# A change to a kernel

A Trainium2 kernel in raw Bass. Each change is traced through the code before it is run; then its result is given, and at the end why.

## The inputs

From the reference program:

~~~python
kernel_name = 'mk_gnn_resnorm_d4_gnn_r8_887f20'
~~~

The reference program's inputs, by name, type and shape:

~~~text
x: float32 [1250, 1024]
src: int32 [21250]
dst: int32 [21250]
L0_gnn_qmask: float32 [50, 60, 2]
L0_gnn_W1: float32 [1024, 512]
L0_gnn_b1: float32 [512]
L0_gnn_gate_w: float32 [4, 1024, 1]
L0_gnn_gate_b: float32 [4, 1]
L1_gnn_W_self0: float32 [1024, 1024]
L1_gnn_W_neigh0: float32 [1024, 1024]
L1_gnn_b0: float32 [1024]
L1_gnn_W_self1: float32 [1024, 1024]
L1_gnn_W_neigh1: float32 [1024, 1024]
L1_gnn_b1: float32 [1024]
L2_gnn_W: float32 [1024, 1024]
L2_gnn_a: float32 [1, 2048]
L3_gnn_W: float32 [1024, 1024]
L3_gnn_b: float32 [1024]
~~~

## The kernel

This version passes the check below. Parts that the changes do not touch are left out, as marked.

~~~python
import numpy as np
import concourse.bass as bass
from concourse import mybir
from contextlib import ExitStack
from dataclasses import dataclass
from itertools import accumulate
N, D, E = 1250, 1024, 21250
T = 125
NT = N // T
NC = E // T
HW = 512
PER = E // N
MARGIN = 250
RING = 8
BATCH = 10
HEAD = 4
# ... lines 17 to 22 stand in the diff
KEYS = 42 * NT
WIN = [(max(0, (T * c - MARGIN) // PER), min(N - 1, (T * c + T - 1 + MARGIN) // PER)) for c in range(NC)]
SPAN = [[b for b in range(NB) if BLOCK[b][0] <= hi and lo < BLOCK[b][1]] for lo, hi in WIN]
C_FIRST = [min(c for c in range(NC) if b in SPAN[c]) for b in range(NB)]
C_LAST = [max(c for c in range(NC) if b in SPAN[c]) for b in range(NB)]
X0_AT = [2 * k for k in range(8)]
X_FROM = 16
X_UNITS = 64
X_AT = [X_FROM + u * (NC - X_FROM) // X_UNITS for u in range(X_UNITS)]
X_END = [X_AT[8 * n + 7] for n in range(8)]
@dataclass
class Job:
    kind: str
    d: int = 0
    half: int = 0
# ... lines 38 to 40 left out
class Waiter:
    def __init__(self, eng):
        self.eng, self.seen = eng, {}
    def wait_ge(self, sem, v):
        if v > self.seen.get(id(sem), 0):
            self.eng.wait_ge(sem, v)
            self.seen[id(sem)] = v
# ... lines 48 to 68 left out
JOBS = schedule()
NJ = len(JOBS)
def numbered(*kinds):
    at = [j for j, job in enumerate(JOBS) if job.kind in kinds]
    return at, {j: i for i, j in enumerate(at)}
XJ, XI = numbered("x1", "z", "self")
MJ, MI = numbered("gate", "mean", "att", "kept", "loop")
# ... lines 76 to 79 left out
for _j, _job in enumerate(JOBS):
    if _job.w >= 0:
        LAST_X[_job.w] = _j
FIRST_X = {h: next(j for j, job in enumerate(JOBS) if job.w == h) for h in LAST_X}
NH = len(LAST_X)
def finishes(j):
    job = JOBS[j]
    if job.kind == "gate" and job.layer == 3:
        return 0
    if job.layer == 2 and job.second and job.half == 1:
        return 1
    if job.kind == "kept":
        return 2
    if job.kind == "loop" and job.half == 1:
        return 3
    return None
FJ = [j for j in range(NJ) if finishes(j) is not None]
FI = {j: i for i, j in enumerate(FJ)}
PJ = [j for j, job in enumerate(JOBS) if job.kind in ("gate", "att", "kept", "loop") or job.second]
PI = {j: i for i, j in enumerate(PJ)}
# ... lines 100 to 117 left out
def m_done(j):
    return MCUM[MI[j]]
def z_generation(job):
    if job.kind == "gate":
        return job.layer
    if job.layer in (1, 2):
        return 4 + 2 * (job.layer - 1) + job.half
    return (8 if job.layer == 3 else 10) + job.half
def z_index(job):
    if job.kind == "x1":
        return job.d
    return NT * z_generation(job) + job.d
# ... lines 130 to 132 left out
for _j, _job in enumerate(JOBS):
# ... lines 134 to 139 left out
ATT = [_j for _j, _job in enumerate(JOBS) if _job.kind == "att"]
# ... lines 141 to 156 left out
for _h in range(1, NH):
# ... lines 158 to 161 left out
    elif FIRST_X[_h] - _f <= 5:
# ... lines 163 to 165 left out
        if _slabs[_ring:]:
            SLAB_AT.setdefault(_f + 1, []).extend(_slabs[_ring:])
            LAST_SLABS.add(_f + 1)
# ... lines 169 to 173 left out
def banks():
    idle, had, held, bank, before = list(range(6)), [None] * 6, {}, {}, {}
    for j, job in enumerate(JOBS):
        if job.kind == "x1":
            b = 4 + j % 2
            bank[j], before[j], had[b] = b, had[b], j
            continue
        b = idle.pop(0)
        bank[j], before[j] = b, had[b]
        had[b] = j
        if job.kind in ("mean", "self"):
            other = held.pop(job.d, None)
            if other is None:
                held[job.d] = j
            else:
                idle += [bank[other], b] if JOBS[other].kind == "mean" else [b, bank[other]]
                had[bank[other]] = had[b] = j
        else:
            idle.append(b)
    return bank, before
BANK, BEFORE = banks()
PARTNER = {}
for _j, _job in enumerate(JOBS):
    if _job.second:
        PARTNER[_j] = next(i for i, o in enumerate(JOBS) if o.kind in ("mean", "self") and o.kind != _job.kind
                           and (o.d, o.half, o.layer) == (_job.d, _job.half, _job.layer))
W2_AT = {}
for _j, _job in enumerate(JOBS):
    if _job.layer == 1 and _job.half == 0 and (_job.kind == "self" or (_job.kind == "z" and _job.d > 3)):
        W2_AT[_j] = len(W2_AT)
def r_uses():
    of, by, n = {}, {}, 0
    for j, job in enumerate(JOBS):
# ... lines 207 to 213 left out
R_OF, R_BY = r_uses()
# ... lines 215 to 218 left out
def tail_groups():
    of, all_ = {}, [6 + i % 2 for i in range(3 * NT + 1)]
    amid = {}
    for j, job in enumerate(JOBS):
        f = finishes(j)
        if j and finishes(j - 1) == 1:
# ... lines 225 to 232 left out
        elif job.layer == 2 and job.second and job.half == 0 and job.d < 4:
# ... lines 234 to 247 left out
def tail_turn(j):
    return j + 3 + (finishes(j) == 1 and JOBS[j].d >= NT - 2)
TAIL_AT = {}
for _j in range(NT - 3, NJ):
    TAIL_AT.setdefault(tail_turn(_j), []).append(_j)
AMID_AT = {tail_turn(j) + 1: j for j in AMID}
TAIL_FIRST = {j for j in FJ if finishes(j) == 1 or finishes(j) == 0 and j + 3 < LAST_GATE}
def same_bank_before(i):
    return next((k for k in range(i - 1, -1, -1) if GROUP_BANK[k] == GROUP_BANK[i]), None)
STORES = [j for j in range(NJ) if any(w not in ("row", "rows", "wc") for _, w, _ in GROUPS[j])]
WC_GROUPS = [i for j in range(NJ) for i, w, _ in GROUPS[j] if w == "wc"]
STORE = {j: i for i, j in enumerate(STORES)}
def gnn_program(nc, xT, x, es, ed, win, W1, b1, gw, gb, Ws0, Wn0, b0, Ws1, Wn1, bb1, W2, a2, W3, b3, out):
# ... lines 261 to 272 left out
    yl_d = dram("yl_d", (NT, 128, HW), f32)
    ul_d = dram("ul_d", (NT, 128, HW), f32)
    m_d = dram("m_d", (NT, 128, NT * T), f32)
    WHALF = [W1]
    for wn, wsf in ((Wn0, Ws0), (Wn1, Ws1)):
        for f in range(2):
            WHALF += [wn[:, f * HW:(f + 1) * HW], wsf[:, f * HW:(f + 1) * HW]]
    for w in (W2, W3):
        WHALF += [w[:, f * HW:(f + 1) * HW] for f in range(2)]
    COLS3 = ((0, 4), (4, 8), (8, 10))
    ctx = ExitStack()
    with ctx:
        def sb(name, shape, dt, c=None):
            return (c or ctx).enter_context(nc.sbuf_tensor(name, shape, dt))
        def sem(name):
            return ctx.enter_context(nc.semaphore(name))
        te, ve, ac, po, sy = nc.tensor, nc.vector, nc.scalar, nc.gpsimd, nc.sync
        wh = [sb(f"wh{i}", [128, HW], fr) for i in range(NSLOT)]
        wl = [sb(f"wl{i}", [128, HW], fr) for i in range(NSLOT)]
        ws = [sb(f"ws{i}", [128, HW], f32) for i in range(2)]
        xs = [sb(f"xs{i}", [128, 8, T], f32) for i in range(2)]
        xh = [sb(f"xh{i}", [128, 8, T], fr) for i in range(2)]
        XL = [sb(f"xl{i}", [128, 2 * HW], fr) for i in range(2)]
# ... lines 296 to 298 left out
        half = sb("half", [128, 2 * NT], f32)
        DEG = sb("DEG", [T, NT], f32)
        DEG3 = sb("DEG3", [T, NT, 3], f32)
        DD, DR, DT = (sb(f"DD{i}", [T, 2, NT], f32) for i in range(3))
        DIS, D3 = DR[:, 0, :], DR[:, 1, :]
        DEGI = sb("DEGI", [T, NT], f32)
        sm = sb("sm", [128, 16], f32)
        flags = sb("flags", [1, 2], i32)
        WC = sb("WC", [128, 2, 8], f32)
        WP = sb("WP", [128, 2, 2, 8], f32)
        GB = sb("GB", [128, 4], f32)
# ... lines 310 to 315 stand in the diff
        Zl = sb("Zl", [T, NT, HW], fr)
        GF = sb("G", [128, NT, HW], f32)
        G = GF[0:T, :, :]
        GW = sb("GW", [128, 2, D], f32)
        B = sb("B", [128, HW], f32)
        GSF = sb("GSF", [128, D], bf)
        GS, GS2 = GSF[0:T, :], GSF[:, 0:HW]
        Mh = [sb("Mh0", [T, NT, T], fr)]
        Ml = [sb("Ml0", [T, NT, T], fr)]
        TF = [sb(f"Tt{i}", [128, NT * T], f32) for i in range(2)]
# ... lines 326 to 339 left out
        zz = sb("zz", [128, HW], bf, ca)
# ... lines 341 to 345 left out
        Mh += [sb(f"Mh{i}", [T, NT, T], fr) for i in (1, 2)]
        Ml += [sb(f"Ml{i}", [T, NT, T], fr) for i in (1, 2)]
        RF = [sb(f"R{i}", [128, HW], f32) for i in range(4)]
        UF = [sb(f"U{i}", [128, HW], f32) for i in range(2)]
        R, U = [r[0:T, :] for r in RF], [u[0:T, :] for u in UF]
# ... lines 351 to 357 left out
        ZB = [(wh[n][0:T, :], wl[n][0:T, :]) for n in range(NSLOT)] + [(t[0:T, 0:HW], t[0:T, HW:2 * HW]) for t in XL]
        STG = [ws[0][:], ws[1][:]] + [TF[i // 2][:, (i % 2) * HW:(i % 2) * HW + HW] for i in range(4)] + [u[:] for u in UF] + \
            [GW[:, 1, f * HW:(f + 1) * HW] for f in range(2)] + [XB[:, f * HW:(f + 1) * HW] for f in range(2)]
        d_edge, d_gb, d_b = sem("d_edge"), sem("d_gb"), sem("d_b")
        d_stage = [sem(f"d_stage{i}") for i in range(12)]
        d_xs = [sem(f"d_xs{i}") for i in range(2)]
        d_ar = [sem(f"d_ar{i}") for i in range(2)]
        d_t = [sem(f"d_t{i}") for i in range(2)]
        d_m = [sem(f"d_m{i}") for i in range(3)]
        d_r = [sem(f"d_r{i}") for i in range(4)]
        d_gw = [sem(f"d_gw{i}") for i in range(2)]
        d_yl = [sem(f"d_yl{i}") for i in range(2)]
        d_ul = [sem(f"d_ul{i}") for i in range(2)]
        d_a = [sem(f"d_a{i}") for i in range(2)]
        d_at = [sem(f"d_at{i}") for i in range(2)]
        d_xt = [sem(f"d_xt{i}") for i in range(2)]
        d_xo = [sem(f"d_xo{i}") for i in range(2)]
        d_ol = [sem(f"d_ol{i}") for i in range(2)]
        d_or = [sem(f"d_or{i}") for i in range(2)]
        s_pad, s_p, s_zz = sem("s_pad"), sem("s_p"), sem("s_zz")
        s_pool0, s_flag, s_a16, s_ok, s_ol, s_ch, s_ev = (sem(n) for n in (
            "s_pool0", "s_flag", "s_a16", "s_ok", "s_ol", "s_ch", "s_ev"))
        s_deg, s_rstd = sem("s_deg"), sem("s_rstd")
        s_xh, s_xl, s_wh, s_wl = (sem(n) for n in ("s_xh", "s_xl", "s_wh", "s_wl"))
        s_tanh, s_sum, s_leak, s_exp, s_mul = (sem(n) for n in ("s_tanh", "s_sum", "s_leak", "s_exp", "s_mul"))
        s_mh, s_ml, s_half, s_diag = (sem(n) for n in ("s_mh", "s_ml", "s_half", "s_diag"))
        s_mm, s_ms, s_tt, s_te = (sem(n) for n in ("s_mm", "s_ms", "s_tt", "s_te"))
        s_zh, s_zl, s_g, s_post, s_pq = (sem(n) for n in ("s_zh", "s_zl", "s_g", "s_post", "s_pq"))
# ... lines 386 to 391 stand in the diff
        def chain(e, ins):
            own[e] += 1
            ins.then_inc(s_own[e], 1)
        def t_release(q, j):
            if j is None:
                return
            q.wait_ge(s_ml, m_done(j))
            if JOBS[j].kind == "att":
                q.wait_ge(s_half, JOBS[j].d + 1)
# ... lines 401 to 404 left out
        def r_release(q, i):
# ... lines 406 to 412 left out
            elif finishes(j) == 3:
                for i in range(2):
                    q.wait_ge(d_or[i], 16 * (JOBS[j].d + 1))
            elif finishes(j) is not None:
                q.wait_ge(s_xo, FI[j] + 1)
            else:
                q.wait_ge(s_post, PI[j] + 1)
        def r_landed(q, i):
            q.wait_ge(d_r[i % 4], 16 * (i // 4 + 1))
# ... lines 422 to 432 left out
        def z_tile(z):
            g, n = divmod(z, NT)
            return (ZB if g in (1, 3) else ZA)[n]
# ... lines 436 to 438 left out
        def x_stored(q, j):
            i = FI[j]
            q.wait_ge(d_xo[i % 2], 16 * (i // 2 + 1))
        def bank_free(q, j):
            o = BEFORE[j]
            if o is None:
                return
            if JOBS[o].kind == "x1":
                q.wait_ge(s_g, JOBS[o].d + 1)
            elif JOBS[o].kind == "z":
                q.wait_ge(s_zl, z_index(JOBS[o]) + 1)
            else:
                q.wait_ge(s_post, PI[o] + 1)
# ... lines 452 to 474 left out
        def u_free(q, j):
            prev = [o for o in PJ if o < j and (JOBS[o].kind in ("att", "kept", "loop") or JOBS[o].second)]
            if len(prev) < 2:
                for g in range(8, 16):
                    if staging(g) > 5:
                        slab_split(q, g)
            for o in prev[-2:]:
                if JOBS[o].layer == 1 and (o != prev[-1] or JOBS[j].layer != 1):
                    q.wait_ge(s_tt, GROUPS[o][-1][0] + 1)
                q.wait_ge(s_post, PI[o] + 1)
        def sync_program(_):
# ... lines 486 to 490 left out
            def load_bias(src, last):
                if last is not None:
                    q.wait_ge(s_post, PI[last] + 1)
                sy.dma_start(B[:], src.rearrange("(o c) -> o c", o=1).partition_broadcast(128)
                             .rearrange("p o c -> p (o c)")).then_inc(d_b, 16)
            def load_gate(k):
# ... lines 497 to 499 left out
                if k >= 2:
                    q.wait_ge(s_zl, NT)
                    if k == 3:
                        q.wait_ge(s_post, PI[J0[1]])
# ... lines 504 to 508 left out
            def load(j):
# ... lines 510 to 543 left out
                if i >= 2:
# ... lines 545 to 547 left out
                    else:
                        q.wait_ge(s_ml, m_done(o))
# ... lines 550 to 558 left out
            def late(j):
                job = JOBS[j]
                if j == LAST_GATE + 2:
                    q.wait_ge(s_post, PI[J0[3]])
# ... lines 563 to 565 left out
                if j in W2_AT:
# ... lines 567 to 569 left out
                    sy.dma_start(RF[i % 4][:], W2[k * 128:(k + 1) * 128, h * HW:(h + 1) * HW]).then_inc(d_r[i % 4], 16)
# ... lines 571 to 649 left out
        def tensor_program(_):
            q = Waiter(te)
            big = {}
# ... lines 653 to 725 left out
            def build():
# ... lines 727 to 729 left out
                te.matmul(bank[7][0:1, 0:1], sm[0:T, 1:2], ones[0:T, 0:1], start=True, stop=True).then_inc(s_row, 1)
# ... lines 731 to 734 left out
                with nc.body("pe_chunks", valid_engines=[te.engine]):
                    for c in range(NC):
                        if c == NC - HINT:
                            hint = te.mark_branch_hint_location()
# ... lines 739 to 750 left out
                    te.br("pe_counted").branch_hint(hint)
                after, q.seen = q.seen, before
                with nc.body("pe_general", valid_engines=[te.engine]):
                    te.sem_inc(gP, 1)
                    for t in range(NT):
                        for b in range(3 * t, 3 * t + 3):
                            zeroed(b, False)
                            w = NT * (BLOCK[b][1] - BLOCK[b][0])
                            with te.Fori(0, NC) as c:
                                te.wait_ge(gS, 2)
                                te.sem_clear(gS)
                                te.matmul(bank[b % 4][0:T, 0:w], oL[0][:, 0, 0:T], oK[0][:, 0:w], start=False,
# ... lines 763 to 771 left out
                    te.br("pe_counted")
# ... lines 773 to 780 left out
            def m_product(j):
                job, i = JOBS[j], MI[j] % 3
                o = bank[BANK[j]][0:T, :]
                z = NT * z_generation(job)
                bank_free(q, j)
                full = job.kind in ("gate", "att", "kept")
                order = LAST_ORDER if j == LAST_GATE else range(NT)
                for n, s in enumerate(order):
                    part = m_done(j) - (j in MSPLIT and s < blocks_of(j, EARLY).stop)
                    zh, zl = z_tile(z + s)
                    q.wait_ge(s_mh, part)
                    q.wait_ge(s_zh, z + s + 1)
                    q.wait_ge(s_zl, z + s + 1)
                    te.matmul(o, Mh[i][:, s, :], zh, start=(n == 0), stop=False)
                    if full:
                        te.matmul(o, Mh[i][:, s, :], zl, start=False, stop=False)
                        q.wait_ge(s_ml, part)
                        m = te.matmul(o, Ml[i][:, s, :], zh, start=False, stop=(n == NT - 1))
                    else:
                        if s == NT - 1:
                            q.wait_ge(s_ml, part)
                            with te.If(big["v"] > 0):
                                for r in range(NT):
                                    te.matmul(o, Ml[i][:, r, :], z_tile(z + r)[0], start=False, stop=False)
                        m = te.matmul(o, Mh[i][:, s, :], zl, start=False, stop=(s == NT - 1))
                    if j == LAST_GATE and n < NT - 1:
                        m.then_inc(s_ms, 1)
# ... lines 808 to 813 stand in the diff
                if d >= 2:
                    q.wait_ge(s_rs, d - 1)
                q.wait_ge(s_te, 3 * NT + 1 + len(AMID) + sum(1 for o in range(j) for _ in GROUPS[o]))
                for c in range(2):
                    m = te.matmul(bank[6 + d % 2][0:T, 0:1], GW[0:T, d % 2, c * T:(c + 1) * T], ones[0:T, 0:1],
                                  start=(c == 0), stop=(c == 1))
                m.then_inc(s_row, 1)
            def tail(j):
                job = JOBS[j]
                f = finishes(j)
                n = 0
                for i, what, b in GROUPS[j]:
# ... lines 826 to 828 left out
                    if f == 2:
                        q.wait_ge(s_post, PI[next(o for o in PJ if JOBS[o].kind == "att" and JOBS[o].d == NT - 1)] + 1)
# ... lines 831 to 834 left out
                    if what == "row":
                        q.wait_ge(s_post, PI[j] + 1)
                        col = PQ[(job.layer + 1) % 2][0]
                        te.transpose(bank[b][0:T, 0:T], col[:, job.d:job.d + 1].to_broadcast([T, T]), ident[0:T, 0:T]) \
                            .then_inc(s_tt, 1)
                        continue
                    if what == "wc":
                        q.wait_ge(s_wc, 1)
                        a, g = divmod(job.d, 2)
                        for k in range(4):
                            m = te.transpose(bank[b][:, k * 128:(k + 1) * 128],
# ... lines 846 to 848 left out
                    if what == "h":
                        q.wait_ge(s_relu, NT * job.half + job.d + 1)
                        src = U[job.d % 2]
                    else:
                        q.wait_ge(s_xo, FI[j] + 1)
                        src = XO[FI[j] % 2]
                    for k in range(4):
                        m = te.transpose(bank[b][:, k * T:(k + 1) * T], src[:, (4 * n + k) * 128:(4 * n + k + 1) * 128],
                                         ident[0:T, 0:T])
                    n += 1
                    m.then_inc(s_tt, 1)
            build()
            for j in range(NT - 1, NJ + 3):
                if j == J0[0]:
                    q.wait_ge(s_ev, NB)
                if j < NJ:
                    if JOBS[j].kind in ("x1", "z", "self"):
                        x_product(j)
# ... lines 867 to 873 stand in the diff
                    q.wait_ge(s_flag, 3)
                    q.wait_ge(s_g, NT)
                    te.matmul(bank[5][0:1, 0:1], sm[0:T, 3:4], ones[0:T, 0:1], start=True, stop=True).then_inc(s_row, 1)
                if j == J0[0] + 4:
                    q.wait_ge(s_flag, 4)
                    big["v"] = te.value_load(flags[0:1, 1:2], min_val=0, max_val=T)
        def scalar_program(_):
            q = Waiter(ac)
            def slab(g):
# ... lines 883 to 889 left out
            def first(j):
# ... lines 891 to 898 left out
                i = MI[j]
# ... lines 900 to 907 left out
                else:
                    a = AI[j]
                    q.wait_ge(d_ar[a % 2], 16 * (a // 2 + 1))
                    if job.kind == "loop":
                        q.wait_ge(s_diag, NT * job.half + job.d + 1)
                    src = Ar[a % 2]
                ac.copy(Mh[i % 3][:], src[:]).then_inc(s_mh, 1)
            def first_part(j, part):
                blocks = blocks_of(j, part)
                if MI[j] >= 3:
                    q.wait_ge(s_mm, MJ[MI[j] - 3] + 1)
                q.wait_ge(s_mul, mul_done(j) if part else mul_early(j))
                ac.copy(Mh[MI[j] % 3][:, blocks, :], Tt[t_slot(j)][:, blocks, :]).then_inc(s_mh, 1)
# ... lines 921 to 953 left out
            def z_upper(i, n, src, scale):
                if scale is None:
                    ac.copy(z_tile(i)[0], src).then_inc(s_zh, 1)
                else:
                    ac.activation(z_tile(i)[0], src, ACT.Copy, scale=scale[:, n:n + 1]).then_inc(s_zh, 1)
            def post(j):
# ... lines 960 to 970 left out
                elif job.layer == 1 and job.second:
                    q.wait_ge(s_post, PI[j] + 1)
                    ac.activation(U[d % 2], U[d % 2], ACT.Relu).then_inc(s_relu, 1)
                elif job.kind in ("att", "kept"):
# ... lines 975 to 978 left out
                    ac.activation(U[0], p, ACT.Relu, scale=RS[:, d:d + 1]).then_inc(s_elu, 1)
                    ac.activation(U[1], p, ACT.Exp, scale=RS[:, d:d + 1]).then_inc(s_elu, 1)
            def apply(j):
# ... lines 982 to 990 left out
                q.wait_ge(s_rstd, i + 1)
# ... lines 992 to 1004 left out
                ac.activation(X[:, HW:D], right, ACT.Identity, bias=m[:, 5:6], scale=m[:, 3:4]).then_inc(s_xo, 1)
                q.wait_ge(s_own["a"], own["a"])
                q.wait_ge(s_xo, i + 1)
                ac.dma_start(x_d[f][JOBS[j].d], XF[i % 2][:]).then_inc(d_xo[i % 2], 16)
            def result(j):
# ... lines 1010 to 1012 left out
                q.wait_ge(s_rstd, FI[j] + 1)
                ac.activation(G[:, d, :], G[:, d, :], ACT.Identity, bias=mv[:, d, 5:6], scale=mv[:, d, 3:4]) \
                    .then_inc(s_xo, 1)
                q.wait_ge(s_xo, FI[j] + 1)
                o = out[d * T:(d + 1) * T, 0:HW]
                ac.dma_start(o[0:120, :], G[0:120, d, :]).then_inc(d_ol[0], 16)
                ac.dma_start(o[120:T, :], G[120:T, d, :]).then_inc(d_ol[1], 16)
            def tail(j):
# ... lines 1021 to 1023 left out
                for i, what, b in GROUPS[j]:
                    q.wait_ge(s_tt, i + 1)
                    if what == "wc":
                        a, g = divmod(job.d, 2)
                        q.wait_ge(s_w2, 16)
                        ac.copy(GW[:, a, g * HW:(g + 1) * HW], bank[b][:]).then_inc(s_te, 1)
# ... lines 1030 to 1051 left out
            def attention_row(j):
# ... lines 1053 to 1056 left out
                ac.copy(PB[:, JOBS[AMID_AT[j]].d, :], bank[b][0:T, 0:T]).then_inc(s_te, 1)
# ... lines 1058 to 1169 left out
        def vector_program(_):
            q = Waiter(ve)
            big = {}
            def mine():
                q.wait_ge(s_own["v"], own["v"])
# ... lines 1175 to 1178 left out
            def second(j):
# ... lines 1180 to 1190 left out
                q.wait_ge(s_mh, m_done(j))
                if job.kind in ("mean", "loop"):
                    M = Ar[AI[j] % 2]
                    with ve.If(big["v"] > 0):
                        ve.tensor_tensor(Ml[i % 3][:], M[:], Mh[i % 3][:].bitcast(f32), ALU.subtract).then_inc(s_ml, 1)
                    with ve.Else():
                        ve.sem_inc(s_ml, 1)
                else:
                    M = Tt[t_slot(j)]
                    ve.tensor_tensor(Ml[i % 3][:], M[:], Mh[i % 3][:].bitcast(f32), ALU.subtract).then_inc(s_ml, 1)
            def second_part(j, part):
                i, blocks = MI[j], blocks_of(j, part)
                q.wait_ge(s_mh, m_done(j) - (part == EARLY))
                ve.tensor_tensor(Ml[i % 3][:, blocks, :], Tt[t_slot(j)][:, blocks, :],
                                 Mh[i % 3][:, blocks, :].bitcast(f32), ALU.subtract).then_inc(s_ml, 1)
            def times(j, part=None):
# ... lines 1207 to 1209 left out
                if job.kind == "gate":
                    q.wait_ge(s_tanh, e_early(j) if part == EARLY else e_done(j))
                    ve.tensor_tensor(t[:, blocks, :], t[:, blocks, :], Ar[a % 2][:, blocks, :], ALU.mult).then_inc(s_mul, 1)
                else:
                    q.wait_ge(s_exp, job.d + 1)
                    ve.scalar_tensor_tensor(t, t, FMAX, Ar[a % 2][:], ALU.min, ALU.mult).then_inc(s_mul, 1)
            def edge(j):
# ... lines 1217 to 1219 left out
                elif job.kind == "loop":
                    a = AI[j]
                    q.wait_ge(d_ar[a % 2], 16 * (a // 2 + 1))
                    ve.tensor_tensor(Ar[a % 2][:, job.d, :], Ar[a % 2][:, job.d, :], ident[0:T, 0:T], ALU.add) \
                        .then_inc(s_diag, 1)
            def leak(j):
                t = Tt[t_slot(j)]
                q.wait_ge(s_sum, JOBS[j].d + 1)
                ve.scalar_tensor_tensor(t, t, 0.1, t, ALU.mult, ALU.max).then_inc(s_leak, 1)
            def row_scale(j):
                d = JOBS[j].d
                q.wait_ge(s_row, 2 + d + 1)
                chain("v", ve.tensor_scalar(RS[:, d:d + 1], bank[6 + d % 2][0:T, 0:1], 1e-5, None, ALU.add))
                mine()
# ... lines 1234 to 1240 left out
            def z_lower(i, n, src, scale):
                zh, zl = z_tile(i)
                q.wait_ge(s_zh, i + 1)
                if scale is None:
                    ve.tensor_tensor(zl, src, zh.bitcast(f32), ALU.subtract).then_inc(s_zl, 1)
                else:
                    ve.scalar_tensor_tensor(zl, src, scale[:, n:n + 1], zh.bitcast(f32), ALU.mult,
                                            ALU.subtract).then_inc(s_zl, 1)
            def gates(i, src, slot, last):
                n = i % NT
                mine()
                if i:
                    q.wait_ge(s_q, i)
                ve.tensor_tensor_reduce(out=GS[:, 0:HW], in0=src, in1=GW[0:T, slot, HW:D], scale=1.0, scalar=0.0,
                                        op0=ALU.mult, op1=ALU.add, accum_out=PQ[slot][1][:, n:n + 1]).then_inc(s_q, 1)
                q.wait_ge(s_q, i + 1)
                ins = ve.tensor_tensor_reduce(out=GS[:, 0:HW], in0=src, in1=GW[0:T, slot, 0:HW], scale=1.0, scalar=0.0,
                                              op0=ALU.mult, op1=ALU.add, accum_out=PQ[slot][0][:, n:n + 1])
                ins.then_inc(last, 1)
            def stats_left(j, left):
                i, d = FI[j], JOBS[j].d
                if i >= NT:
                    q.wait_ge(s_rstd, i - NT + 1)
                mine()
                chain("v", ve.bn_stats(st[:, d, 0:6], left))
            def stats(j, right):
                i, d = FI[j], JOBS[j].d
                m = mv[:, d, :]
                if i >= NT:
                    q.wait_ge(s_xo, i - NT + 1)
                mine()
                chain("v", ve.bn_stats(st[:, d, 6:12], right))
                mine()
                chain("v", ve.bn_aggr(m[:, 0:2], st[:, d, :]))
                mine()
                ve.tensor_scalar(m[:, 2:3], m[:, 1:2], 1e-5, None, ALU.add).then_inc(s_post, 1)
            def apply_right(j):
# ... lines 1278 to 1283 stand in the diff
                i, d = FI[j], JOBS[j].d
                q.wait_ge(s_xo, i + 1)
                q.wait_ge(s_te, WC_GROUPS[-1] + 1)
                if d:
                    q.wait_ge(s_pq, d)
                mine()
                chain("v", ve.tensor_tensor_reduce(out=GS[:], in0=XO[i % 2][:], in1=GW[0:T, 0, :], scale=1.0, scalar=0.0,
                                                   op0=ALU.mult, op1=ALU.add, accum_out=PQ[0][1][:, d:d + 1]))
                mine()
                ve.tensor_tensor_reduce(out=GS[:], in0=XO[i % 2][:], in1=GW[0:T, 1, :], scale=1.0, scalar=0.0,
                                        op0=ALU.mult, op1=ALU.add, accum_out=PQ[0][0][:, d:d + 1]).then_inc(s_pq, 1)
            def post(j):
                job = JOBS[j]
                d = job.d
                p = bank[BANK[j]][0:T, :]
                if job.kind == "x1":
                    z_lower(d, d, G[:, d, :], DIS)
                elif job.kind == "z":
                    z_lower(z_index(job), d, p, D3 if job.layer == 4 else None)
                elif job.kind == "gate":
# ... lines 1304 to 1307 left out
                    ve.scalar_tensor_tensor(G[:, d, :], p, DIS[:, d:d + 1], G[:, d, :], ALU.mult, ALU.add).then_inc(s_g, 1)
                    q.wait_ge(s_g, NT * (k + 1) + d + 1)
                    if k < 3:
                        q.wait_ge(d_gw[(k + 1) % 2], 16 * ((k + 1) // 2 + 1))
                        if PI[j]:
                            q.wait_ge(s_post, PI[j])
                        i = NT * (k + 1) + d
                        gates(i, G[:, d, :], (k + 1) % 2, s_post)
                        z_lower(i, d, G[:, d, :], DIS)
                    else:
                        r = R_OF[j][0]
                        r_landed(q, r)
                        stats_left(j, R[r % 4])
                        stats(j, G[:, d, :])
                elif job.kind in ("mean", "self"):
                    if not job.second:
                        return
                    if finishes(j) is not None:
                        stats_left(j, G[:, d, :])
                    q.wait_ge(s_mm, j + 1)
                    pa, ps = (j, PARTNER[j]) if job.kind == "mean" else (PARTNER[j], j)
                    pa, ps = bank[BANK[pa]][0:T, :], bank[BANK[ps]][0:T, :]
                    q.wait_ge(d_b, 16 * (2 + 2 * (job.layer - 1) + job.half))
                    u = U[d % 2]
                    u_free(q, j)
                    chain("v", ve.scalar_tensor_tensor(u, pa, DEGI[:, d:d + 1], B[0:T, :], ALU.mult, ALU.add))
                    mine()
                    if job.layer == 1:
                        ve.tensor_tensor(u, u, ps, ALU.add).then_inc(s_post, 1)
                        return
                    chain("v", ve.tensor_tensor(u, u, ps, ALU.add))
                    r = R_OF[j][0]
                    r_landed(q, r)
                    mine()
                    if job.half == 0:
                        ve.tensor_tensor(G[:, d, :], u, R[r % 4], ALU.add).then_inc(s_post, 1)
                    else:
                        chain("v", ve.tensor_tensor(R[r % 4], u, R[r % 4], ALU.add))
                        stats(j, R[r % 4])
                elif job.kind in ("att", "kept"):
                    f = job.half
                    if f:
                        stats_left(j, G[:, d, :])
                    q.wait_ge(s_elu, 2 * (NT * f + d) + 2)
                    chain("v", ve.scalar_tensor_tensor(U[0], U[1], 1.0, U[0], ALU.min, ALU.add))
                    r = R_OF[j][0]
                    r_landed(q, r)
                    mine()
                    o = G[:, d, :] if f == 0 else R[r % 4]
                    ins = ve.scalar_tensor_tensor(o, U[0], -1.0, R[r % 4], ALU.add, ALU.add)
                    if f == 0:
                        ins.then_inc(s_post, 1)
                    else:
                        chain("v", ins)
# ... lines 1362 to 1371 stand in the diff
                    r = R_OF[j][0]
                    r_landed(q, r)
                    mine()
                    o = G[:, d, :] if f == 0 else R[r % 4]
# ... lines 1376 to 1381 stand in the diff
            def w2_step(j):
                g, r = W2_AT[j], R_OF[j][0]
                h, k = divmod(g, 8)
                r_landed(q, r)
                if g:
                    q.wait_ge(s_w2, g)
                for i in range(2):
                    q.wait_ge(d_gw[i], 16 * 3)
                    mine()
                    ins = ve.tensor_tensor_reduce(out=GS2[:], in0=RF[r % 4][:], in1=GW[:, i, h * HW:(h + 1) * HW], scale=1.0, scalar=0.0,
                                                  op0=ALU.mult, op1=ALU.add, accum_out=WP[:, h, i, k:k + 1])
                    if i == 0:
                        chain("v", ins)
                    else:
                        ins.then_inc(s_w2, 1)
                if g == 15:
                    q.wait_ge(s_w2, g + 1)
                    mine()
                    ve.tensor_tensor(WC[:], WP[:, 0, :, :], WP[:, 1, :, :], ALU.add).then_inc(s_wc, 1)
            def x1_post(d):
                q.wait_ge(s_mm, d + 1)
                q.wait_ge(d_b, 16)
# ... lines 1404 to 1407 left out
                ve.tensor_tensor(G[:, d, :], bank[BANK[d]][0:T, :], B[0:T, :], ALU.add).then_inc(s_g, 1)
                q.wait_ge(s_g, d + 1)
                gates(d, G[:, d, :], 0, s_p)
            def large():
                mine()
                chain("v", ve.reduce_max(sm[0:T, 2:3], DEG[:], AXX))
                mine()
                ve.tensor_scalar(sm[0:T, 3:4], sm[0:T, 2:3], 4096.0, None, ALU.is_gt).then_inc(s_flag, 1)
            def large_known():
                q.wait_ge(s_row, 2)
                ve.tensor_copy(flags[0:1, 1:2], bank[5][0:1, 0:1]).then_inc(s_flag, 1)
                q.wait_ge(s_flag, 4)
                big["v"] = ve.value_load(flags[0:1, 1:2], min_val=0, max_val=T)
            def prologue():
                ve.memset(zz[:], 0.0).then_inc(s_zz, 1)
                q.wait_ge(d_edge, 48)
                chain("v", ve.tensor_copy(ef[:], ei[:]))
                mine()
                chain("v", ve.tensor_tensor(wt[:, 0, :], wn_[:, 0, :], ef[:, 1, :], ALU.subtract))
                chain("v", ve.tensor_tensor(wt[:, 1, :], ef[:, 1, :], wn_[:, 1, :], ALU.subtract))
                mine()
                chain("v", ve.reduce_max(sm[0:T, 0:1], wt[:].rearrange("p a c -> p (a c)"), AXX))
                mine()
                ve.tensor_scalar(sm[0:T, 1:2], sm[0:T, 0:1], 0.0, None, ALU.is_gt).then_inc(s_flag, 1)
                chain("v", ve.tensor_scalar(hi[:], ef[:, 0, :], 1.0 / T, -62.0 / T, ALU.mult, ALU.add))
                mine()
                chain("v", ve.tensor_scalar(lo[:], hi[:], 12582912.0, None, ALU.add))
                mine()
                chain("v", ve.tensor_scalar(hi[:], lo[:], -12582912.0, None, ALU.add))
                mine()
                q.wait_ge(s_row, 1)
                ve.tensor_copy(flags[0:1, 0:1], bank[7][0:1, 0:1]).then_inc(s_flag, 1)
                chain("v", ve.scalar_tensor_tensor(lo[:], hi[:], -float(T), ef[:, 0, :], ALU.mult, ALU.add))
                chain("v", ve.scalar_tensor_tensor(key[:], ef[:, 1, :], float(NT), hi[:], ALU.mult, ALU.add))
                mine()
                chain("v", ve.tensor_copy(lo16[:], lo[:].unsqueeze(2).to_broadcast([T, NC, 2])))
                chain("v", ve.tensor_tensor(kb[:], key[:], wn_[:, 2, :], ALU.subtract))
                mine()
# ... lines 1446 to 1461 left out
            def build():
# ... lines 1463 to 1486 left out
                with ve.Else():
# ... lines 1488 to 1492 left out
                    for t in range(NT):
                        for b in range(3 * t, 3 * t + 3):
                            w = NT * (BLOCK[b][1] - BLOCK[b][0])
                            with ve.Fori(0, NC) as c:
# ... lines 1497 to 1500 left out
                                ve.tensor_scalar(oK[0][:, 0:w], iot[:, 0:w], float(NT * BLOCK[b][0]), key[:, bass.ds(c, 1)],
                                                 ALU.add, ALU.is_equal).then_inc(gS, 1)
# ... lines 1503 to 1508 left out
                        if t == 8:
                            for d in range(3):
                                z_lower(d, d, G[:, d, :], DIS)
# ... lines 1512 to 1514 left out
                for d in range(3, 5):
                    z_lower(d, d, G[:, d, :], DIS)
# ... lines 1517 to 1521 left out
                for d in range(5, NT - 1):
                    z_lower(d, d, G[:, d, :], DIS)
                x1_post(NT - 1)
            def degrees(u, w):
                q.wait_ge(s_te, at_group(w - 1, 2) + 1)
                chain("v", ve.reduce_sum(DEG[:, u:w], DEG3[:, u:w, :], AXX))
                mine()
                chain("v", ve.tensor_scalar(DD[:, 0, u:w], DEG[:, u:w], 1.0, None, ALU.max))
                chain("v", ve.tensor_scalar(DD[:, 1, u:w], DEG[:, u:w], 1.0, None, ALU.add))
                mine()
# ... lines 1532 to 1536 left out
            for j in range(NT - 1, NJ + 3):
# ... lines 1538 to 1545 left out
                if j - 2 < NJ:
                    after_apply(j - 2)
                if j < NJ and JOBS[j].kind == "att":
# ... lines 1549 to 1555 left out
                    second(z0)
                    for g in range(8, 16):
                        slab(g)
                    second(z1)
                for i in LOAD_AT.get(j, []):
                    if JOBS[i].kind == "loop":
                        edge(i)
                if j in SPLIT_AHEAD:
                    second(j + 3)
                if j + 1 == J0[0]:
# ... lines 1566 to 1572 stand in the diff
                if j + 1 == J0[0]:
                    second_part(j + 1, REST)
                    times(j + 2, EARLY)
                    times(j + 2, REST)
                elif j + 1 in MSPLIT:
                    times(j + 1, REST)
                    times(j + 2, REST)
                    second_part(j + 1, REST)
                if not early:
                    lower(j)
# ... lines 1583 to 1590 left out
        def gpsimd_program(_):
            q = Waiter(po)
            def mine():
                q.wait_ge(s_own["p"], own["p"])
            def rsqrt(o, v, tmp, exponent):
                chain("p", po.tensor_tensor(o, v, exponent, ALU.pow))
                mine()
                chain("p", po.tensor_tensor(tmp, o, o, ALU.mult))
                mine()
                chain("p", po.tensor_tensor(tmp, tmp, v, ALU.mult))
                mine()
                chain("p", po.tensor_scalar(tmp, tmp, -0.5, 1.5, ALU.mult, ALU.add))
                mine()
                return po.tensor_tensor(o, o, tmp, ALU.mult)
            def ahead(j):
# ... lines 1606 to 1609 left out
                r = R_OF[j]
                r_landed(q, r[0])
                if job.layer == 1:
                    r_landed(q, r[1])
                    if d >= 2:
                        q.wait_ge(d_ul[d % 2], 16 * (d // 2))
                    po.tensor_tensor(UF[d % 2][:], RF[r[0] % 4][:], RF[r[1] % 4][:], ALU.add).then_inc(s_pu, 1)
                else:
                    q.wait_ge(s_zl, 3 * NT + d + 1)
                    q.wait_ge(s_post, PI[j] + 1)
                    po.tensor_tensor(G[:, d, :], R[r[0] % 4], G[:, d, :], ALU.add).then_inc(s_pu, 1)
            def second(j):
# ... lines 1622 to 1629 left out
                chain("p", po.tensor_tensor(s, t[:, 0:5, :], t[:, 5:10, :], ALU.add))
                mine()
                chain("p", po.tensor_tensor(s[:, 0:2, :], s[:, 0:2, :], s[:, 2:4, :], ALU.add))
                mine()
                po.tensor_tensor(s[:, 0, :], s[:, 0, :], s[:, 4, :], ALU.add).then_inc(s_half, 1)
            def soon(j):
                if finishes(j) is None:
                    return
                i = FI[j]
                m = mv[:, JOBS[j].d, :]
# ... lines 1640 to 1645 stand in the diff
            def rsqrt_degrees(u, w, n):
                q.wait_ge(s_deg, n)
                rsqrt(DR[:, :, u:w], DD[:, :, u:w], DT[:, :, u:w], half[0:T, :].rearrange("p (a c) -> p a c", a=2)[:, :, u:w]) \
                    .then_inc(s_deg, 1)
            po.iota(iot[:], [[1, KEYS]], base=0, channel_multiplier=0, allow_small_or_imprecise_dtypes=True) \
                .then_inc(s_pool0, 1)
            chain("p", po.memset(ident[:], 0.0))
            mine()
            po.affine_select(out=ident[:], in_=ident[:], compare_op=ALU.not_equal, fill=1.0, base=0,
                             pattern=[[-1, 128]], channel_multiplier=1).then_inc(s_pool0, 1)
            po.memset(ones[:], 1.0).then_inc(s_pool0, 1)
            chain("p", po.memset(half[:], -0.5))
            mine()
            for i, t in enumerate(AF16 + AT16):
                po.memset(t[96:128, :, :], 0.0).then_inc(s_pad, 1)
# ... lines 1661 to 1663 left out
            for j in range(NT - 1, NJ + 3):
                for i in FIRST_AT.get(j, []):
                    second(i)
                if j == J0[0]:
                    build_over(q)
                    q.wait_ge(s_deg, 4)
                    for i, t in enumerate(XF):
                        po.memset(t[96:128, :], 0.0).then_inc(s_pad, 1)
                        q.wait_ge(s_pad, 7 + i)
                if j < NJ:
# ... lines 1674 to 1712 left out
~~~

## The check

Each version is built for the chip and then run in the instruction-level simulator with its race detector on. The run must end, and the outputs must be finite and agree with the reference within bounds. A version can fail by a data race, a semaphore race, a deadlock, NaN or inf, wrong values, a read of memory that it has not written, or a refusal by the build. The simulator fills memory that was never written with NaN and refuses most reads of bytes that still belong to an earlier tile.

## Change 1, to the kernel above

~~~diff
--- before.py
+++ after.py
@@ -17,6 +17,7 @@
 HINT = 30
 PAIRS = (T + 1) // 2
 NSLOT = 8
+PARTS = ((0, HW // 2), (HW // 2, HW))
 CUTS = ((0, 42), (42, 84), (84, 125))
 BLOCK = [(T * b + u, T * b + w) for b in range(NT) for u, w in CUTS]
 NB = len(BLOCK)
@@ -310,6 +311,7 @@
         PQ = [[sb(f"P{i}", [T, NT], f32), sb(f"Q{i}", [T, NT], f32)] for i in range(2)]
         RS = sb("RS", [T, NT], f32)
         st = sb("st", [T, NT, 12], f32)
+        st4 = sb("st4", [T, 4, 6], f32)
         mv = sb("mv", [T, NT, 6], f32)
         bank = [ctx.enter_context(nc.psum_tensor(f"bank{i}", [128, HW], f32)) for i in range(8)]
         Zh = sb("Zh", [T, NT, HW], fr)
@@ -386,6 +388,8 @@
         s_xr = sem("s_xr")
         s_xo, s_relu, s_rs, s_elu, s_w2, s_wc = (sem(n) for n in ("s_xo", "s_relu", "s_rs", "s_elu", "s_w2", "s_wc"))
         s_row, s_q, s_pu = (sem(n) for n in ("s_row", "s_q", "s_pu"))
+        s_part = sem("s_part")
+        s_root = sem("s_root")
         s_own = {n: sem(f"s_own_{n}") for n in ("v", "a", "p")}
         gS, gP = sem("gS"), sem("gP")
         own = {"v": 0, "a": 0, "p": 0}
@@ -808,6 +812,25 @@
                     if n == 5:
                         attention_row(j)
                 m.then_inc(s_mm, 1)
+            def last_product():
+                j = NJ - 1
+                i, z = MI[j] % 3, NT * z_generation(JOBS[j])
+                bank_free(q, j)
+                q.wait_ge(s_mh, m_done(j))
+                q.wait_ge(s_ml, m_done(j))
+                q.wait_ge(s_zh, z + NT)
+                q.wait_ge(s_zl, z + NT)
+                for u, w in PARTS:
+                    o = bank[BANK[j]][0:T, u:w]
+                    for s in range(NT):
+                        zh, zl = z_tile(z + s)
+                        te.matmul(o, Mh[i][:, s, :], zh[:, u:w], start=(s == 0), stop=False)
+                        if s == NT - 1:
+                            with te.If(big["v"] > 0):
+                                for r in range(NT):
+                                    te.matmul(o, Ml[i][:, r, :], z_tile(z + r)[0][:, u:w], start=False, stop=False)
+                        m = te.matmul(o, Mh[i][:, s, :], zl[:, u:w], start=False, stop=(s == NT - 1))
+                    m.then_inc(s_part, 1)
             def row_sums(j):
                 d = JOBS[j].d
                 q.wait_ge(s_half, d + 1)
@@ -867,7 +890,10 @@
                     else:
                         if JOBS[j].kind == "att":
                             row_sums(j)
-                        m_product(j)
+                        if j < NJ - 1:
+                            m_product(j)
+                        else:
+                            last_product()
                 for i in TAIL_AT.get(j, []):
                     tail(i)
                 if j == J0[0]:
@@ -1278,6 +1304,34 @@
                 d, r = JOBS[j].d, R[R_OF[j][0] % 4]
                 q.wait_ge(s_rstd, FI[j] + 1)
                 ve.tensor_scalar(r, r, mv[:, d, 3:4], mv[:, d, 5:6], ALU.mult, ALU.add).then_inc(s_xr, 1)
+            def last_post():
+                j = NJ - 1
+                d, p, r = JOBS[j].d, bank[BANK[j]][0:T, :], R_OF[j][0]
+                u = U[d % 2]
+                u_free(q, j)
+                r_landed(q, r)
+                for n, (a, b) in enumerate(PARTS):
+                    q.wait_ge(s_part, n + 1)
+                    chain("v", ve.scalar_tensor_tensor(u[:, a:b], p[:, a:b], D3[:, d:d + 1], B[0:T, a:b], ALU.mult, ALU.add))
+                    mine()
+                    chain("v", ve.scalar_tensor_tensor(R[r % 4][:, a:b], u[:, a:b], 0.0, R[r % 4][:, a:b], ALU.max, ALU.add))
+                    mine()
+                    chain("v", ve.bn_stats(st4[:, 2 + n, :], R[r % 4][:, a:b]))
+                q.wait_ge(s_xo, FI[j] - NT + 1)
+                mine()
+                chain("v", ve.bn_aggr(mv[:, d, 0:2], st4[:]))
+                m = mv[:, d, :]
+                ve.tensor_scalar(m[:, 2:3], m[:, 1:2], 1e-5, None, ALU.add).then_inc(s_post, 1)
+                chain("v", ve.tensor_scalar(m[:, 4:5], m[:, 1:2], 1e-5, -0.5, ALU.add, ALU.mult))
+                apply_right(j - 1)
+                q.wait_ge(s_root, 1)
+                mine()
+                chain("v", ve.tensor_scalar(m[:, 4:5], m[:, 3:4], m[:, 3:4], m[:, 4:5], ALU.mult, ALU.mult))
+                mine()
+                chain("v", ve.tensor_scalar(m[:, 3:4], m[:, 4:5], 1.5, m[:, 3:4], ALU.add, ALU.mult))
+                mine()
+                ve.tensor_scalar(m[:, 5:6], m[:, 0:1], m[:, 3:4], -1.0, ALU.mult, ALU.mult).then_inc(s_rstd, 1)
+                apply_right(j)
             def after_apply(j):
                 if finishes(j) != 1:
                     return
@@ -1362,10 +1416,11 @@
                         stats(j, R[r % 4])
                 elif job.kind == "loop":
                     f = job.half
-                    if f:
-                        stats_left(j, G[:, d, :])
+                    q.wait_ge(d_b, 16 * (6 + f))
+                    if j == NJ - 1:
+                        last_post()
+                        return
                     q.wait_ge(s_mm, j + 1)
-                    q.wait_ge(d_b, 16 * (6 + f))
                     u = U[d % 2]
                     u_free(q, j)
                     chain("v", ve.scalar_tensor_tensor(u, p, D3[:, d:d + 1], B[0:T, :], ALU.mult, ALU.add))
@@ -1376,6 +1431,12 @@
                     ins = ve.scalar_tensor_tensor(o, u, 0.0, R[r % 4], ALU.max, ALU.add)
                     if f == 0:
                         ins.then_inc(s_post, 1)
+                        q.wait_ge(s_post, PI[j] + 1)
+                        if d < NT - 1:
+                            stats_left(FJ[3 * NT + d], G[:, d, :])
+                        else:
+                            for n, (a, b) in enumerate(PARTS):
+                                chain("v", ve.bn_stats(st4[:, n, :], G[:, d, a:b]))
                     else:
                         chain("v", ins)
                         stats(j, R[r % 4])
@@ -1566,7 +1627,7 @@
                     times(j + 1, REST)
                 if j < NJ:
                     post(j)
-                if j - 1 < NJ and finishes(j - 1) == 3:
+                if j < NJ - 1 and finishes(j - 1) == 3:
                     apply_right(j - 1)
                 if j in W2_AT:
                     w2_step(j)
@@ -1640,6 +1701,9 @@
                 if i >= NT:
                     q.wait_ge(s_xo, i - NT + 1)
                 q.wait_ge(s_post, PI[j] + 1)
+                if j == NJ - 1:
+                    po.tensor_tensor(m[:, 3:4], m[:, 2:3], half[0:T, 0:1], ALU.pow).then_inc(s_root, 1)
+                    return
                 chain("p", rsqrt(m[:, 3:4], m[:, 2:3], m[:, 4:5], half[0:T, 0:1]))
                 mine()
                 po.tensor_scalar(m[:, 5:6], m[:, 0:1], m[:, 3:4], -1.0, ALU.mult, ALU.mult).then_inc(s_rstd, 1)
~~~

### Trace

1. The hunks, in order.
- `PARTS = ((0, 256), (256, 512))`, since `HW // 2` is 256.
- New SBUF tensor `st4`, shape [125, 4, 6] fp32.
- New semaphores `s_part`, `s_root`.
- New `last_product()` on TensorE: two accumulation groups in `bank[BANK[j]]`, columns 0:256 and 256:512, each ending in `then_inc(s_part, 1)`; no `s_mm` increment.
- The TensorE loop calls `last_product()` for `j == NJ - 1`.
- New `last_post()` on VectorE: reads the bank per part, writes `U`, `R`, `st4[:, 2:4]`, `mv`; increments `s_post`, `s_rstd`; waits on `s_part`, `s_xo`, `s_root`.
- `post`, kind "loop": `stats_left` removed for `f == 1`, the `d_b` wait moved up, the last job diverted.
- `post`, `f == 0`: left statistics computed at once, into `st` for `d < 9` and into `st4[:, 0:2]` for `d == 9`.
- The VectorE loop calls `apply_right(j - 1)` only for `j < NJ - 1`.
- GpSimd `soon`: for the last job only a `pow` into `m[:, 3:4]`, incrementing `s_root`.

2. Space. `st4` adds 4 × 6 × 4 = 96 bytes per partition, and two semaphores are added. The growth is small and the total cannot be formed from the printed lines.

3. Accumulation flags in `last_product`. Part 0 issues `start=(s == 0)` on columns 0:256, runs s = 0 to 9, and stops at s = 9. Part 1 then issues `start=True` on columns 256:512 of the same bank. Does that destroy part 0? The Trainium skill, "PSUM — Partial Sum Buffer", states that a first matmul clears the written-bits of the whole bank on its quadrants but leaves the data. Part 0 receives no further matmul after s = 9, so its sum stays readable. The values in both halves are right.

4. Inputs of `last_product`. It waits on `s_mh` and `s_ml` at `m_done(j)`, and on `s_zh` and `s_zl` at `z + NT`. For a layer-4 job of half 1, `z_generation` is 11, so z = 110 and the wait value is 120, the value the old loop reached at s = 9 (`z + s + 1`). `bank_free(q, j)` is kept. All operands are covered before the first matmul.

5. The bank shared by TensorE and VectorE. Each bank is [128, 512] fp32, 2 KiB per partition, so both parts lie in one bank, partitions 0 to 124, all four quadrants.
- TensorE, part 0: the last matmul carries `m.then_inc(s_part, 1)`, giving `s_part` = 1.
- TensorE, part 1: 20 matmuls into `bank[BANK[j]][0:T, 256:512]` follow with no wait in front of them; the loop `for u, w in PARTS` contains no `wait_ge`.
- VectorE, n = 0: `q.wait_ge(s_part, 1)`, then `scalar_tensor_tensor(u[:, 0:256], p[:, 0:256], ...)` reads the bank.
- VectorE, n = 1: `q.wait_ge(s_part, 2)` orders the second read after every matmul.

Is the n = 0 read ordered against the part 1 writes? It is released by the increment that precedes them, and TensorE waits on nothing that VectorE increments after the read. The same skill page states that two engines on one bank and quadrant collide even at disjoint columns, and that PSUM must be guarded by bank and quadrant, not by address. The read of columns 0:256 and the writes to columns 256:512 are unordered on every schedule: a PSUM bank conflict.

6. The missing `s_mm` increment. `s_mm` now ends at NJ − 1. The printed waits are `q.wait_ge(s_mm, j + 1)` in the "loop" branch, skipped for the last job by `return`, and `MJ[MI[j] - 3] + 1`, which names a job three products earlier. Neither asks for NJ. The ScalarE `post` and the end of the sync program are left out, so a further wait there cannot be checked.

7. Moved left statistics. For `f == 0`, `ins.then_inc(s_post, 1)` is followed by `q.wait_ge(s_post, PI[j] + 1)`, which orders the write of `G[:, d, :]` before `bn_stats` reads it. With FI = 30 + d, `stats_left` waits for `s_rstd` ≥ 21 + d, an increment from the "kept" jobs, after their `bn_aggr` read of `st[:, d, :]`. For d = 0 that is 21, for d = 8 it is 29. For d = 9 the two `bn_stats` fill `st4[:, 0, :]` and `st4[:, 1, :]`; `last_post` fills slots 2 and 3. The `mine()` before `bn_aggr` covers all four chained writes, so `st4` is fully written before it is read. The four groups hold 256 elements each.

8. Neighbours of `bn_aggr` in `last_post`. The lines are `chain("v", ve.bn_aggr(mv[:, d, 0:2], st4[:]))`, then `m = mv[:, d, :]`, then `ve.tensor_scalar(m[:, 2:3], m[:, 1:2], 1e-5, None, ALU.add)`. In `stats` a `mine()` stands between these two instructions; here none does. `bn_aggr` writes `m[:, 1:2]` and the next VectorE instruction reads it. The Trainium skill, "VectorE: DVE Perf Modes", states that the drain after an operation does not make a same-engine read-after-write safe. The following `tensor_scalar(m[:, 4:5], m[:, 1:2], ...)` has no wait either. This is a second unordered pair, in SBUF.

9. The inverse root. GpSimd waits for `s_post` ≥ `PI[j] + 1`, writes o = v^(−0.5) into `m[:, 3:4]` and increments `s_root`. VectorE holds −0.5·v in `m[:, 4:5]`, forms o·o·(−0.5·v), then (that + 1.5)·o, which equals the Newton step in `rsqrt`. Each link has `mine()`, and `q.wait_ge(s_root, 1)` precedes the first read of `m[:, 3:4]`. The two pointer scalars are both fp32 in SBUF.

10. Counts on `s_rstd`. There are 40 finishing jobs. GpSimd gives increment 39 for job NJ − 2, VectorE gives increment 40. `apply_right(j - 1)` waits for 39 before VectorE issues its own increment, so the two engines' increments are ordered. GpSimd reaches 39 before its wait for the last `s_post`, which VectorE issues before `apply_right(j - 1)`, so no cycle forms.

11. Calls of `apply_right`. The loop condition `j < NJ - 1` drops the calls for jobs NJ − 2 and NJ − 1, and `last_post` makes both. `apply_right(j)` waits for `s_rstd` ≥ 40, the engine's own increment, which orders the write of `m[:, 5:6]`; that instruction followed a `mine()` covering `m[:, 3:4]`. Each finishing job is still applied once.

12. Weighing. Two faults follow from printed lines, both certain on every schedule. The first met is the bank conflict of step 5, in the first trip of the `PARTS` loop of `last_post`. The second is the unguarded read after `bn_aggr` of step 8, a few instructions later, which stands even if the detector tracked PSUM by address only. The possible hang of step 6 rests on lines left out and ranks below both. The run is expected to stop with a data race.

Verdict before the run: it fails with a data race (chance of passing: 3 in 100).

### Result

The version failed with a data race.

~~~text
PsumBankConflict: PSUM bank conflict (core 0): DVE READ(bank5) and the earlier PE WRITE(bank5) both use PSUM bank 5, partitions 0-31, and nothing orders them: the earlier instruction is PE instruction #6954 and engine DVE is only synchronized with PE instructions through #6934.
Prior Instruction I-10121 :  PE Matmult out=[dt.float32@bank5_set+256:[[512, 125], [1, 256]]] in=[dt.float32r@Zl_set+4864:[[5120, 125], [1, 256]], dt.float32r@Mh2_set+1125:[[1250, 125], [1, 125]]] start_tensor_calc=False stop_tensor_calc=True tile_size=(128, 128) tile_position=(0, 0)  update:S[s_part]++1
Current Instruction I-13984 : DVE TensorScalarPtr wait:S[s_part]>=1 out=[dt.float32@U1_set:[[512, 125], [1, 256]]] in=[dt.float32@bank5_set:[[512, 125], [1, 256]], dt.float32@DD1_set+19:[[20, 125], [1, 1]], dt.float32@B_set:[[512, 125], [1, 256]]] op0=AluOpType.mult reverse0=False op1=AluOpType.add reverse1=False apply_transpose=False is_tensor_scalar_addr=False is_scalar_tensor_tensor=True is_tensor_tensor_scan=False negate_second_output=False  update:S[s_own_v]++1
~~~

## Trying a fix

Step 5 found it: DVE's wait `s_part` >= 1 reaches PE only through #6934, while part 1's 20 matmuls end at #6954 in the same bank 5. Part 1 needs its own free bank, which keeps the overlap. Step 8's missing `mine()` is mended too.

~~~diff
--- before.py
+++ after.py
@@ -194,4 +194,5 @@
     return bank, before
 BANK, BEFORE = banks()
+LAST_BANKS = (BANK[NJ - 1], BANK[NJ - 6])
 PARTNER = {}
 for _j, _job in enumerate(JOBS):
@@ -821,6 +822,7 @@
                 q.wait_ge(s_zh, z + NT)
                 q.wait_ge(s_zl, z + NT)
-                for u, w in PARTS:
-                    o = bank[BANK[j]][0:T, u:w]
+                q.wait_ge(s_post, PI[NJ - 6] + 1)
+                for n, (u, w) in enumerate(PARTS):
+                    o = bank[LAST_BANKS[n]][0:T, u:w]
                     for s in range(NT):
                         zh, zl = z_tile(z + s)
@@ -1307,9 +1309,10 @@
             def last_post():
                 j = NJ - 1
-                d, p, r = JOBS[j].d, bank[BANK[j]][0:T, :], R_OF[j][0]
+                d, r = JOBS[j].d, R_OF[j][0]
                 u = U[d % 2]
                 u_free(q, j)
                 r_landed(q, r)
                 for n, (a, b) in enumerate(PARTS):
+                    p = bank[LAST_BANKS[n]][0:T, :]
                     q.wait_ge(s_part, n + 1)
                     chain("v", ve.scalar_tensor_tensor(u[:, a:b], p[:, a:b], D3[:, d:d + 1], B[0:T, a:b], ALU.mult, ALU.add))
@@ -1321,4 +1324,5 @@
                 mine()
                 chain("v", ve.bn_aggr(mv[:, d, 0:2], st4[:]))
+                mine()
                 m = mv[:, d, :]
                 ve.tensor_scalar(m[:, 2:3], m[:, 1:2], 1e-5, None, ALU.add).then_inc(s_post, 1)
~~~

Six banks rotate, so job NJ - 6 and the last job hold different ones. The `s_post` wait orders that older job's reads before part 1 writes, and VectorE posts it without needing the last product. The new `mine()` orders `bn_aggr` before its readers. Likely the last six jobs are all "loop" jobs; the left-out schedule and a possible left-out wait for NJ on `s_mm` are the remaining risks. Chance of passing: 82 in 100.

The patched version passed the check.

The passing run confirms that the patch cures the bank conflict, though it was not run on a chip. Part 0 keeps its early release at `s_part` = 1, and VectorE can still read it while part 1 is being written, so the aim of the change is kept. The new `s_post` wait also stands before part 0, whose bank needs only `bank_free`; it could be placed between the parts. The added `mine()` was not tested alone. That the last six jobs are "loop" jobs was a guess at left-out lines.

## Why change 1 failed

The Trainium skill, "PSUM — Partial Sum Buffer", gives the rule: two engines on one bank and quadrant collide even at disjoint columns. Before the change `m.then_inc(s_mm, 1)` followed the last matmul into the bank, and `post` waited for it. A chip would be harmed where the accesses overlap in time: that page reports a collision error, status 1004, and wrong reads (not run).

The trace in hindsight. The forecast of a data race was right, and step 5 decided it. One statement of step 6 is false: it lists two printed waits on `s_mm`, but `q.wait_ge(s_mm, j + 1)` in the branch for "mean" and "self" and `q.wait_ge(s_mm, d + 1)` in `x1_post` are printed too. Neither belongs to the last job, so the step's conclusion holds. The doubt of step 6 is settled: the patched version also omits the `s_mm` increment for the last job, and its run ends. The second fault of step 8 is absent from the patched version, which adds the `mine()`; no run shows it alone. Steps 4, 7, 10 and 11 took the job order (last job of layer 4 and half 1, FI = 30 + d, 40 finishing jobs) from a schedule that is left out.

To carry over. When a matmul result is split by columns so that another engine can read the first part early, check that each part has its own PSUM bank, or that in a shared bank the read is ordered against the later part's matmuls: either it waits for the last of them, or they wait for the read. A bank borrowed for the second part must have its previous reader ordered before the first write.
